# A change to a kernel

A Trainium2 kernel in raw Bass. Each change is traced through the code before it is run; then its result is given, and at the end why.

## The inputs

From the reference program:

~~~python
kernel_name = 'mk_adaln_attn_ffn_d1_seqx_r8_3db5d1'
~~~

The reference program's inputs, by name, type and shape:

~~~text
x: float32 [128, 32, 512]
itok_B_0_15: int32 [128]
itok_B_78_3631: int32 [128]
L0_cond_weights: float32 [16, 32, 32]
L0_attn_Wq: float32 [4096, 512]
L0_attn_Wkr: float32 [512, 512]
L0_attn_Wdk: float32 [512, 512]
L0_attn_Wupk: float32 [512, 512]
L0_attn_Wupv: float32 [1024, 512]
L0_attn_Wo: float32 [512, 4096]
L0_cond2_log_dt: float32 [32]
L0_cond2_C: float32 [32, 64, 2]
L0_cond2_log_A_real: float32 [32, 64]
L0_cond2_A_imag: float32 [32, 64]
L0_cond2_D: float32 [32]
L0_ffn_W: float32 [512, 512]
L0_ffn_b: float32 [512]
L0_ffn_A: float32 [512, 32]
L0_ffn_Bmat: float32 [32, 512]
L0_ffn_LiMEs: float32 [8, 32]
~~~

## The kernel

This version passes the check below. Parts that the changes do not touch are left out, as marked.

~~~python
from contextlib import ExitStack
import math
import numpy as np
import concourse.bass as bass
from concourse import mybir
F32 = mybir.dt.float32
F32R = mybir.dt.float32r
I32 = mybir.dt.int32
ALU = mybir.AluOpType
ACT = mybir.ActivationFunctionType
AX = mybir.AxisListType
P = 128
BATCH, SEQ, DM = 128, 32, 512
TOK = BATCH * SEQ
KB = DM // P
KVH, GRP, HD = 8, 4, 128
CH = 512
BCH = CH // SEQ
QTOK = 1024
NQ = TOK // QTOK
UPQ = KVH * (QTOK // CH)
TPC = CH // P
NST, NSTATE = 16, 64
NE, RANK = 8, 32
# ... lines 25 to 40 left out
C_ID = C_MASK + SEQ
# ... lines 42 to 62 left out
    quarter = np.where(im, 1, 0)
# ... lines 64 to 67 left out
def weights_and_ssm(nc, io, scratch):
    with ExitStack() as ctx:
        def sb(name, shape, dt=F32):
            return ctx.enter_context(nc.sbuf_tensor(name, shape, dt))
        def sem(name):
            return ctx.enter_context(nc.semaphore(name))
        cst = sb("a_cst", [P, C_W])
        wdk = sb("a_wdk", [P, KB, DM])
        wupk = sb("a_wupk", [P, KB, DM])
        wupv = sb("a_wupv", [P, KB, KVH * HD])
        wkr = sb("a_wkr", [P, KB, DM])
        wkv = sb("a_wkv", [P, 2, KVH, 2 * HD])
        condi = sb("a_condi", [NST, BATCH], I32)
        condf = sb("a_condf", [NST, BATCH])
        onehot = sb("a_onehot", [NST, BATCH])
        wcond = sb("a_wcond", [NST, SEQ * SEQ])
        wg = sb("a_wg", [P, SEQ * SEQ])
# ... lines 85 to 93 left out
        ang = sb("a_ang", [P, SEQ, NANG])
        turn = sb("a_turn", [P, SEQ, NANG])
        sn = sb("a_sn", [P, SEQ, NANG])
# ... lines 97 to 101 left out
        zrow = sb("a_zrow", [SEQ, P])
# ... lines 103 to 109 stand in the diff
        folded = sem("a_folded")
# ... lines 111 to 113 left out
        mags, ang_ready, sines = sem("a_mags"), sem("a_ang_ready"), sem("a_sines")
# ... lines 115 to 121 left out
        block = ctx.enter_context(nc.Block())
# ... lines 123 to 139 stand in the diff
                sp.wait_ge(unfolded, 3 * (m + 1))
                sp.wait_ge(roped, m + 1)
                sp.dma_start(scratch["wkv"][m], wkv[:, m % 2, :, :]).then_inc(wkv_out[m % 2], 16)
# ... lines 143 to 151 left out
        def _(pool):
# ... lines 153 to 166 stand in the diff
                act.activation(wkv[:, m % 2, :, 0:HD].rearrange("p h (a r) -> p h a r", a=2)[:, :, :, 32:64],
                               pe[0][:].rearrange("p (h a r) -> p h a r", h=KVH, a=2), ACT.Copy).then_inc(unfolded, 1)
                for j in range(2):
# ... lines 170 to 186 stand in the diff
                        w = wupk[:, c, :] if j == 0 else wupv[:, c, (j - 1) * 512:j * 512]
                        mm = t.matmul(pe[j][:], wdk[:, c, m * P:(m + 1) * P], w, start=c == 0, stop=c == KB - 1)
                    mm.then_inc(folded, 1)
# ... lines 190 to 195 left out
        def _(v):
            done = [0]
            def then(ins):
                done[0] += 1
                ins.then_inc(chain, 1)
                v.wait_ge(chain, done[0])
# ... lines 202 to 242 left out
            for s in range(NSEC):
                a, b = SECO[s], SECO[s] + SECW[s]
                then(v.tensor_scalar(ang[:, :, a:b], ang[:, :, a:b],
                                     cst[:, C_PHASE + NSEC + s:C_PHASE + NSEC + s + 1], None, ALU.add))
            then(v.tensor_scalar(turn[:], ang[:], 1.0 / TWO_PI, MAGIC, ALU.mult, ALU.add))
            then(v.tensor_scalar(turn[:], turn[:], -MAGIC, None, ALU.add))
# ... lines 249 to 255 stand in the diff
                v.tensor_copy(wkv[:, m % 2, :, 0:HD].rearrange("p h (a r) -> p h a r", a=2)[:, :, :, 0:32],
                              wkr[:, m, :].rearrange("p (h a r) -> p h a r", h=KVH, a=2)).then_inc(roped, 1)
# ... lines 258 to 305 left out
def attention(nc, io, scratch):
    with ExitStack() as ctx:
        def sb(name, shape, dt=F32):
            return ctx.enter_context(nc.sbuf_tensor(name, shape, dt))
        def sem(name):
            return ctx.enter_context(nc.semaphore(name))
        cst = sb("b_cst", [P, C_W])
        h_hi, h_lo = sb("h_hi", [P, KB, QTOK], F32R), sb("h_lo", [P, KB, QTOK], F32R)
# ... lines 314 to 326 stand in the diff
        red = sb("b_red", [P, 2, GRP * TPC])
        rcp = sb("b_rcp", [P, GRP * TPC])
        diag = sb("b_diag", [P, TPC, 4, GRP * SEQ])
        o_hi, o_lo = sb("o_hi", [P, GRP, CH], F32R), sb("o_lo", [P, GRP, CH], F32R)
        bdc = sb("b_bdc", [P, QTOK // P, P])
        proj = [ctx.enter_context(nc.psum_tensor(f"proj{i}", [P, 512], F32)) for i in range(3)]
        ps = ctx.enter_context(nc.psum_tensor("scores", [P, 512], F32))
        pv = [ctx.enter_context(nc.psum_tensor(f"pv{i}", [P, 512], F32)) for i in range(2)]
# ... lines 335 to 341 stand in the diff
        h_mm, h_hi_done, h_lo_done = sem("h_mm"), sem("h_hi_done"), sem("h_lo_done")
        proj_done = sem("proj_done")
        swap_done = sem("swap_done")
# ... lines 345 to 350 stand in the diff
        smax = sem("smax")
        exp_done = sem("exp_done")
        diag_done = sem("diag_done")
# ... lines 354 to 388 stand in the diff
            sp.wait_ge(w_lo_done, 3)
            def load_tokens(q):
                for half_ in range(2):
                    sp.dma_start(xt[:, 4 * half_:4 * half_ + 4, :],
                                 io["x_tok"][bass.ds(q * QTOK + half_ * 512, 512), :]
                                 .rearrange("(t p) f -> p t f", p=P)).then_inc(x_in, 16)
                for b in range(4):
# ... lines 396 to 485 stand in the diff
            def out_hi(n):
                for t in range(TPC):
                    act.wait_ge(pv_done, n * 4 + (t - 3))
# ... lines 489 to 520 stand in the diff
                return ap.unsqueeze(2).to_broadcast([P, GRP * TPC, SEQ])
            def softmax_front(n):
                v.wait_ge(scores_done, n)
                v.transpose(sc[:].rearrange("p a k -> p (a k)"), ps[:]).then_inc(turned, 1)
# ... lines 525 to 530 left out
            def softmax_back(n):
# ... lines 532 to 538 left out
                for b in range(4):
                    ins = v.transpose(diag[32 * b:32 * b + 32, :, b, :],
# ... lines 541 to 548 stand in the diff
                    v.wait_ge(o_hi_done, n * 4 + (t - 3))
                    def view(o):
                        return o[:, :, t * P:(t + 1) * P].rearrange("p g (b s) -> p b g s", b=4)
                    v.tensor_tensor(view(o_lo), pv[t % 2][:].rearrange("p (b g s) -> p b g s", b=4, g=GRP),
                                    view(o_hi).bitcast(F32), ALU.subtract).then_inc(o_lo_done, 1)
            def accumulate(n, c):
                for o in range(KB):
# ... lines 556 to 588 stand in the diff
                for k in range(blocks):
                    (l_hi, l_lo), (r_hi, r_lo) = left(k), right(k)
                    t_.matmul(out, l_hi, r_hi, start=k == 0, stop=False)
                    t_.matmul(out, l_hi, r_lo, start=False, stop=False)
                    mm = t_.matmul(out, l_lo, r_hi, start=False, stop=k == blocks - 1)
# ... lines 594 to 619 stand in the diff
                for t in range(TPC):
                    if t >= 2:
# ... lines 622 to 661 stand in the diff
                    if t >= 2:
                        t_.wait_ge(h_lo_done, q * (QTOK // P) + (t - 1))
                    for k in range(KB):
                        mm = t_.matmul(pv[t % 2][:, k * P:(k + 1) * P], xt[:, t, k * P:(k + 1) * P], bdc[:, t, :],
                                       start=True, stop=True)
                    mm.then_inc(h_mm, 1)
# ... lines 668 to 680 stand in the diff
            return ctx.enter_context(nc.sbuf_tensor(name, shape, dt))
        def sem(name):
            return ctx.enter_context(nc.semaphore(name))
        cst = sb("c_cst", [P, C_W])
# ... lines 685 to 688 left out
        lens = sb("c_lens", [P, BATCH])
# ... lines 690 to 701 stand in the diff
        row = sb("c_row", [P, 2, NT])
# ... lines 703 to 705 left out
        bank = [ctx.enter_context(nc.psum_tensor(f"c_ps{i}", [P, 512], F32)) for i in range(8)]
        cst_in, x2_in, par_in, len_in = sem("c_cst_in"), sem("c_x2_in"), sem("c_par_in"), sem("c_len_in")
        toep_in = [sem(f"toep_in{i}") for i in range(HU)]
# ... lines 709 to 721 stand in the diff
        out_done = [sem(f"out_done{i}") for i in range(4)]
# ... lines 723 to 727 left out
        def _(sp):
# ... lines 729 to 738 left out
            with sp.Fori(0, SEQ // HU - 1) as g:
                for i in range(HU):
                    sp.wait_ge(conv_done, g * HU + (i + 1))
                    sp.wait_ge(cst_in, 16)
# ... lines 743 to 750 stand in the diff
            sp.wait_ge(pick_clear, 1)
            sp.dma_start(pick[0:RANK, 0:NE], io["limesT"]).then_inc(pick_in, 16)
            sp.dma_start(pick[RANK:, NE:], io["consts"][0:NE, C_ID:C_ID + NE]).then_inc(pick_in, 16)
# ... lines 754 to 759 left out
            for o in range(KB):
                sp.wait_ge(out_done[o], NCH * 16)
# ... lines 762 to 769 stand in the diff
        @block.tensor
        def _(t_):
            t_.wait_ge(x2_in, KB * 16)
            with t_.Fori(0, SEQ // HU) as g:
                for i in range(HU):
                    t_.wait_ge(toep_in[i], g * 16 + 16)
                    t_.wait_ge(y_done, g * HU + (i + 1))
                    for d in range(KB):
                        mm = t_.matmul(bank[i][:, d * P:].rearrange("p (o b) -> p o b", b=P),
                                       toep[:, i, d * P:(d + 1) * P],
                                       at_position(x2[:, 0:KB - d, :], g * HU + i),
# ... lines 781 to 787 stand in the diff
# ... lines 788 to 802 left out
            def base(c):
                for o in range(KB):
                    t_.wait_ge(base_done, c * KB + (o + 1))
                    for k in range(KB):
# ... lines 807 to 813 stand in the diff
# ... lines 814 to 818 left out
            for i in range(4):
                t_.wait_ge(w_copied, i + 1)
                if i >= 2:
# ... lines 822 to 840 stand in the diff
                    cols = bass.ds(c * (2 * CH) + i * CH, CH)
                    act.activation(zh[0:RANK, cols], bank[4 + i][0:RANK, :], ACT.Copy).then_inc(zh_done, 1)
# ... lines 843 to 845 left out
# ... lines 846 to 851 stand in the diff
            def then(ins):
                done[0] += 1
                ins.then_inc(chain, 1)
                v.wait_ge(chain, done[0])
# ... lines 856 to 876 left out
            def base(c):
                for o in range(KB):
                    v.wait_ge(base_mm, c * KB + (o + 1))
# ... lines 880 to 887 stand in the diff
            then(v.tensor_scalar(big[:, 3, :], big[:, 3, :], 0.5, None, ALU.mult))
            then(v.tensor_scalar(g0[:], gate[:, :, 0:NE], big[:, 3, 0:1], None, ALU.mult))
# ... lines 890 to 904 left out
            then(v.tensor_tensor(g0[:], g0[:], g2[:], ALU.mult))
            then(v.tensor_reduce(row[:, 0, :], g0[:], AX.X, ALU.add))
# ... lines 907 to 912 stand in the diff
            for i in range(4):
                v.wait_ge(mix_mm, i + 1)
# ... lines 915 to 921 stand in the diff
                    v.wait_ge(delta_mm, c * KB + (o + 1))
                    if not first:
# ... lines 924 to 929 left out
def program(nc, io, out):
    scratch = {
        "wg": nc.dram_tensor("wg_scratch", [BATCH, SEQ * SEQ], F32, kind="Internal").ap(),
        "wkv": nc.dram_tensor("wkv_scratch", [KB, P, KVH, 2 * HD], F32, kind="Internal").ap(),
        "kpad": nc.dram_tensor("kpad_scratch", [SEQ, KPAD], F32, kind="Internal").ap(),
        "x2T": nc.dram_tensor("x2T_scratch", [DM, TOK], F32, kind="Internal").ap(),
# ... lines 936 to 946 left out
    tok = x.reshape(TOK, DM)
# ... lines 948 to 963 left out
    arrays, io = {}, {}
# ... lines 965 to 967 left out
        io[name] = nc.dram_tensor(f"in_{name}", a.shape, mybir.dt.from_np(a.dtype), kind="ExternalInput").ap()
# ... lines 969 to 973 left out
~~~

## The check

Each version is built for the chip and then run in the instruction-level simulator with its race detector on. The run must end, and the outputs must be finite and agree with the reference within bounds. A version can fail by a data race, a semaphore race, a deadlock, NaN or inf, wrong values, a read of memory that it has not written, or a refusal by the build. The simulator fills memory that was never written with NaN and refuses most reads of bytes that still belong to an earlier tile. The race detector takes semaphore waits and drains, with what follows from them, as order. Queue order serves between TensorE's matmuls and transposes, except in the row-tile case below; on another engine it does not order a compute instruction's write after an earlier compute instruction's read, whatever the distance. It also counts as data races, when nothing orders them, two engines on one PSUM bank and 32-partition quadrant, reads included; two matmuls from different row tiles of one tiling mode into one bank and quadrant; and two Pool instructions in which different Q7 cores both read or both write the same 16 partitions, the cores being counted from each operand's start partition. A wait on an engine's compute instruction covers its earlier compute instructions. Most reads of SBUF or PSUM bytes last written under another tensor's name are refused, padding included.

## Change 1, to the kernel above

~~~diff
--- before.py
+++ after.py
@@ -103,7 +103,8 @@
         pe = [ctx.enter_context(nc.psum_tensor(f"a_pe{i}", [P, 512], F32)) for i in range(3)]
         pg = ctx.enter_context(nc.psum_tensor("a_pg", [P, 2, 512], F32))
         pk = ctx.enter_context(nc.psum_tensor("a_pk", [P, 2, 512], F32))
-        cst_in, ssm_in, w_in, cond_in = sem("a_cst_in"), sem("a_ssm_in"), sem("a_w_in"), sem("a_cond_in")
+        cst_in, ssm_in, cond_in = sem("a_cst_in"), sem("a_ssm_in"), sem("a_cond_in")
+        wdk_in, wupk_in, wupv_in, wkr_in = (sem(f"a_{x}_in") for x in ("wdk", "wupk", "wupv", "wkr"))
         hot = sem("a_hot")
         gathered = sem("a_gathered")
         wg_ready = sem("a_wg_ready")
@@ -123,17 +124,17 @@
         @block.sync
         def _(sp):
             sp.dma_start(cst[:], io["consts"]).then_inc(cst_in, 16)
+            sp.dma_start(condi[:], io["cond"].partition_broadcast(NST)).then_inc(cond_in, 16)
+            sp.dma_start(wcond[:], io["w_cond"]).then_inc(cond_in, 16)
+            sp.dma_start(wdk[:], io["wdk"].rearrange("(c p) n -> p c n", p=P)).then_inc(wdk_in, 16)
+            sp.dma_start(wupk[:], io["wupkT"].rearrange("(c p) n -> p c n", p=P)).then_inc(wupk_in, 16)
             for n, name in ((0, "log_A_real"), (2, "A_imag"), (3, "C_re"), (4, "C_im")):
                 for half in range(2):
                     sp.dma_start(par[half * NSTATE:(half + 1) * NSTATE, n, :], io[name]).then_inc(ssm_in, 16)
             sp.dma_start(par[:, 1, :], io["log_dt"].partition_broadcast(P)).then_inc(ssm_in, 16)
             sp.dma_start(dskip[:], io["D"].rearrange("(a h) -> a h", a=1)).then_inc(ssm_in, 16)
-            sp.dma_start(condi[:], io["cond"].partition_broadcast(NST)).then_inc(cond_in, 16)
-            sp.dma_start(wcond[:], io["w_cond"]).then_inc(cond_in, 16)
-            sp.dma_start(wdk[:], io["wdk"].rearrange("(c p) n -> p c n", p=P)).then_inc(w_in, 16)
-            sp.dma_start(wupk[:], io["wupkT"].rearrange("(c p) n -> p c n", p=P)).then_inc(w_in, 16)
-            sp.dma_start(wupv[:], io["wupvT"].rearrange("(c p) n -> p c n", p=P)).then_inc(w_in, 16)
-            sp.dma_start(wkr[:], io["wkrT"].rearrange("(c p) n -> p c n", p=P)).then_inc(w_in, 16)
+            sp.dma_start(wupv[:], io["wupvT"].rearrange("(c p) n -> p c n", p=P)).then_inc(wupv_in, 16)
+            sp.dma_start(wkr[:], io["wkrT"].rearrange("(c p) n -> p c n", p=P)).then_inc(wkr_in, 16)
             sp.wait_ge(wg_ready, 2)
             sp.dma_start(scratch["wg"], wg[:]).then_inc(stored, 16)
             for m in range(KB):
@@ -153,14 +154,17 @@
             pool.memset(zrow[:], 0.0).then_inc(zeroed, 1)
         @block.scalar
         def _(act):
+            for j in range(2):
+                act.wait_ge(gathered, j + 1)
+                act.activation(wg[:, j * 512:(j + 1) * 512], pg[:, j, :], ACT.Copy).then_inc(wg_ready, 1)
             act.wait_ge(xy_ready, 1)
             act.activation(tnh[:], xy[:, 0, :], ACT.Tanh, scale=0.5).then_inc(mags, 1)
             act.wait_ge(mag_ready, 1)
             act.activation(mag[:], mag[:], ACT.Exp).then_inc(mags, 1)
-            for j in range(2):
-                act.wait_ge(gathered, j + 1)
-                act.activation(wg[:, j * 512:(j + 1) * 512], pg[:, j, :], ACT.Copy).then_inc(wg_ready, 1)
             for m in range(KB):
+                if m == 2:
+                    act.wait_ge(ang_ready, 1)
+                    act.activation(sn[:], ang[:], ACT.Sin).then_inc(sines, 1)
                 if m >= 2:
                     act.wait_ge(wkv_out[m % 2], 16)
                 act.wait_ge(folded, 3 * m + 1)
@@ -170,17 +174,18 @@
                     act.wait_ge(folded, 3 * m + 2 + j)
                     act.activation(wkv[:, m % 2, 4 * j:4 * j + 4, HD:2 * HD],
                                    pe[1 + j][:].rearrange("p (h d) -> p h d", h=4), ACT.Copy).then_inc(unfolded, 1)
-            act.wait_ge(ang_ready, 1)
-            act.activation(sn[:], ang[:], ACT.Sin).then_inc(sines, 1)
         @block.tensor
         def _(t):
             t.wait_ge(hot, 1)
             for j in range(2):
                 t.matmul(pg[:, j, :], onehot[:], wcond[:, j * 512:(j + 1) * 512],
                          start=True, stop=True).then_inc(gathered, 1)
-            t.wait_ge(w_in, 64)
+            t.wait_ge(wdk_in, 16)
+            t.wait_ge(wupk_in, 16)
             for m in range(KB):
                 for j in range(3):
+                    if m == 0 and j == 1:
+                        t.wait_ge(wupv_in, 16)
                     if m:
                         t.wait_ge(unfolded, 3 * (m - 1) + j + 1)
                     for c in range(KB):
@@ -249,7 +254,7 @@
             then(v.scalar_tensor_tensor(ang[:], turn[:], -TWO_PI, ang[:], ALU.mult, ALU.add))
             then(v.tensor_scalar(ang[:], ang[:], 3.1415925, None, ALU.min))
             v.tensor_scalar(ang[:], ang[:], -3.1415925, None, ALU.max).then_inc(ang_ready, 1)
-            v.wait_ge(w_in, 64)
+            v.wait_ge(wkr_in, 16)
             for m in range(KB):
                 if m >= 2:
                     v.wait_ge(wkv_out[m % 2], 16)
@@ -314,13 +319,14 @@
         acc = sb("b_acc", [P, KB, QTOK])
         wq_hi, wq_lo = (sb(f"wq_{x}", [P, 2, KB, GRP * HD], F32R) for x in ("hi", "lo"))
         wkv_hi, wkv_lo = (sb(f"wkv_{x}", [P, 2, KB, 2 * HD], F32R) for x in ("hi", "lo"))
-        wo_hi, wo_lo = (sb(f"wo_{x}", [P, 2, GRP, DM], F32R) for x in ("hi", "lo"))
+        wo_hi, wo_lo = (sb(f"wo_{x}", [P, GRP, DM], F32R) for x in ("hi", "lo"))
         stage = sb("b_stage", [P, 2, 2, 512])
         work = sb("b_work", [P, GRP * CH + 5 * CH])
         qT = work[:, 0:GRP * CH].rearrange("p (g t) -> p g t", g=GRP)
         swapped = work[:, GRP * CH:GRP * CH + 5 * CH].rearrange("p (i t) -> p i t", i=5)
-        xt = work[:, 0:8 * DM].rearrange("p (t f) -> p t f", t=8)
+        xt = sb("b_xt", [P, QTOK // P, DM])
         kT = sb("b_kT", [P, CH])
+        vT = sb("b_vT", [P, CH])
         v_sb = sb("b_v", [P, TPC, HD])
         sc = sb("b_sc", [P, GRP * TPC, SEQ])
         pr = sb("b_pr", [P, GRP * TPC, SEQ])
@@ -335,7 +341,8 @@
         po = [ctx.enter_context(nc.psum_tensor(f"po{i}", [P, 512], F32)) for i in range(2)]
         cst_in = sem("b_cst_in")
         x_in, bdc_in = sem("x_in"), sem("bdc_in")
-        acc_in, acc_out = sem("acc_in"), sem("acc_out")
+        acc_in = [sem("acc_in0"), sem("acc_in1")]
+        acc_out = [sem("acc_out0"), sem("acc_out1")]
         stage_in = [sem("stage_in0"), sem("stage_in1")]
         w_hi_done, w_lo_done = sem("w_hi_done"), sem("w_lo_done")
         cleared = sem("b_cleared")
@@ -345,6 +352,8 @@
         cos_done = sem("cos_done")
         sin_done = sem("sin_done")
         rope_done = sem("rope_done")
+        vT_done = sem("vT_done")
+        v_mm = sem("v_mm")
         v_done = sem("v_done")
         scores_done = sem("scores_done")
         turned = sem("turned")
@@ -354,35 +363,49 @@
         pv_done, o_hi_done, o_lo_done = sem("pv_done"), sem("o_hi_done"), sem("o_lo_done")
         wo_done, acc_done = sem("wo_done"), sem("acc_done")
         block = ctx.enter_context(nc.Block())
-        SLOT = {i: i % 3 for i in range(6)}
+        Q0, Q1, Q2, KEYS, VALUES, Q3 = range(6)
+        ROPED = (Q0, Q1, Q2, KEYS, Q3)
         ropes = {"q": (cst[:, C_ROPE:C_ROPE + SEQ], cst[:, C_ROPE + SEQ:C_ROPE + 2 * SEQ]),
                  "k": (cst[:, C_ROPE + 2 * SEQ:C_ROPE + 3 * SEQ], cst[:, C_ROPE + 3 * SEQ:C_ROPE + 4 * SEQ])}
+        def head(i):
+            return 3 if i == Q3 else i
         def target(i):
-            return kT[:] if i == 3 else qT[:, min(i, 3), :]
+            return kT[:] if i == KEYS else qT[:, head(i), :]
         def by_position(ap):
             return ap.rearrange("p (b s) -> p b s", s=SEQ)
         def table(i, which):
-            return ropes["k" if i == 3 else "q"][which].unsqueeze(1).to_broadcast([P, BCH, SEQ])
-        PIECES = [(wq_hi, wq_lo, 0), (wq_hi, wq_lo, 2), (wkv_hi, wkv_lo, 0), (wo_hi, wo_lo, 0), (wo_hi, wo_lo, 2)]
-        def half(tensor, w, k0, j):
-            if tensor in (wkv_hi, wkv_lo):
-                return tensor[:, w, 2 * j:2 * j + 2, :].rearrange("p k n -> p (k n)")
-            return tensor[:, w, k0 + j, :]
-        def quarter(eng, q, prologue, step, finish):
-            prologue(q)
-            step(0, q * UPQ, (4 * q, 1, (0, 1)))
-            with eng.Fori(0, 3) as j:
-                n0 = q * UPQ + j * 4
-                pair = q * 4 + j
-                step(1, n0 + 1, (pair, 1, (2, 3, 4)))
-                step(2, n0 + 2, (pair + 1, 0, (0, 1)))
-                step(3, n0 + 3, (pair + 1, 0, (2, 3, 4)))
-                step(4, n0 + 4, (pair + 1, 1, (0, 1)))
-            n0 = q * UPQ
-            step(13, n0 + 13, (q * 4 + 3, 1, (2, 3, 4)))
-            step(14, n0 + 14, None)
-            step(15, n0 + 15, None)
-            finish(n0 + 16)
+            return ropes["k" if i == KEYS else "q"][which].unsqueeze(1).to_broadcast([P, BCH, SEQ])
+        QA, QB, OA, OB, KV = range(5)
+        FIRST_PIECES = ((0, QA, 0), (1, QB, 0), (2, KV, 0))
+        def pieces(w, second):
+            kinds = (KV,) if second else (QA, QB, OA, OB)
+            return [(5 * w + 3 + kind, kind, 1 - w) for kind in kinds]
+        def half(kind, part, w, j):
+            if kind == KV:
+                return (wkv_hi, wkv_lo)[part][:, w, 2 * j:2 * j + 2, :].rearrange("p k n -> p (k n)")
+            if kind in (OA, OB):
+                return (wo_hi, wo_lo)[part][:, 2 * (kind - OA) + j, :]
+            return (wq_hi, wq_lo)[part][:, w, 2 * kind + j, :]
+        def prev(n):
+            return not isinstance(n, int) or n > 0
+        def listed(u, last):
+            every = pieces((u // 2) % 2, u % 2 == 1)
+            return [x for x in every if x[1] in (OA, OB)] if last else every
+        def schedule(eng, mix, step, finish):
+            def middle(q, last):
+                with eng.Fori(0, 3) as j:
+                    for u in range(1, 5):
+                        step(u, q * UPQ + j * 4 + u, q * 4 + j + u // 4, q, False)
+                for u in range(13, 16):
+                    step(u, q * UPQ + u, q * 4 + 3, q, last and u >= 14)
+            mix(0)
+            step(0, 0, 0, 0, False)
+            with eng.Fori(0, NQ - 1) as q:
+                middle(q, False)
+                mix(q + 1)
+                step(0, q * UPQ + UPQ, q * 4 + 4, q + 1, False)
+            middle(NQ - 1, True)
+            finish(NQ * UPQ)
         @block.sync
         def _(sp):
             sp.dma_start(cst[:], io["consts"]).then_inc(cst_in, 16)
@@ -396,90 +419,104 @@
                     sp.dma_start(bdc[32 * b:32 * b + 32, :, 32 * b:32 * b + 32],
                                  scratch["wg"].rearrange("(t b) (c d) -> b c t d", b=4, c=SEQ)
                                  [b, :, bass.ds(q * (QTOK // P), QTOK // P), :]).then_inc(bdc_in, 16)
-            def load_sums(start):
-                sp.dma_start(acc[:], io["xT"].rearrange("(o p) t -> p o t", p=P)[:, :, bass.ds(start, QTOK)])\
-                  .then_inc(acc_in, 16)
-            def load_weights(q):
-                with sp.Fori(0, KVH // 2) as pair:
-                    for w in range(2):
-                        for piece in range(5):
-                            sp.wait_ge(w_lo_done, (q * 4 + pair) * 20 + (10 * w + 2 * piece + 1))
-                            sp.wait_ge(cst_in, 16)
-                            dst = stage[:, (w + piece) % 2, :, :]
-                            if piece < 2:
-                                src = io["wqT"].rearrange("(k p) (m n) -> p k m n", p=P, n=GRP * HD)[
-                                    :, 2 * piece:2 * piece + 2, bass.ds(pair * 2 + w, 1), :]
-                                dst = dst.unsqueeze(2)
-                            elif piece == 2:
-                                src = scratch["wkv"].rearrange("k p h n -> p k h n")[:, :, bass.ds(pair * 2 + w, 1), :]
-                                dst = dst.rearrange("p a (k n) -> p (a k) n", k=2).unsqueeze(2)
-                            else:
-                                src = io["woT"].rearrange("(h g p) o -> p h g o", p=P, g=GRP)[
-                                    :, bass.ds(pair * 2 + w, 1), 2 * (piece - 3):2 * (piece - 3) + 2, :]
-                                dst = dst.unsqueeze(1)
-                            sp.dma_start(dst, src).then_inc(stage_in[(w + piece) % 2], 16)
-            def store_sums(q):
-                sp.wait_ge(acc_done, (q + 1) * (4 * UPQ))
+            def load_sums(c, start):
+                sp.dma_start(acc[:, :, c * CH:(c + 1) * CH],
+                             io["xT"].rearrange("(o p) t -> p o t", p=P)[:, :, bass.ds(start, CH)])\
+                  .then_inc(acc_in[c], 16)
+            def store_sums(q, c):
+                sp.wait_ge(acc_done, q * (4 * UPQ) + (4 * (UPQ - 1 + c) + 1))
                 sp.wait_ge(cst_in, 16)
-                sp.dma_start(scratch["x2T"].rearrange("(o p) t -> p o t", p=P)[:, :, bass.ds(q * QTOK, QTOK)], acc[:])\
-                  .then_inc(acc_out, 16)
+                sp.dma_start(scratch["x2T"].rearrange("(o p) t -> p o t", p=P)[:, :, bass.ds(q * QTOK + c * CH, CH)],
+                             acc[:, :, c * CH:(c + 1) * CH]).then_inc(acc_out[c], 16)
+            def load_piece(pair, place, kind, own, following):
+                sp.wait_ge(w_lo_done, pair * 20 + (2 * place + 1))
+                sp.wait_ge(cst_in, 16)
+                dst = stage[:, place % 2, :, :]
+                if kind in (QA, QB):
+                    src = io["wqT"].rearrange("(k p) (m n) -> p k m n", p=P, n=GRP * HD)[
+                        :, 2 * kind:2 * kind + 2, bass.ds(following, 1), :]
+                    dst = dst.unsqueeze(2)
+                elif kind == KV:
+                    src = scratch["wkv"].rearrange("k p h n -> p k h n")[:, :, bass.ds(following, 1), :]
+                    dst = dst.rearrange("p a (k n) -> p (a k) n", k=2).unsqueeze(2)
+                else:
+                    g = 2 * (kind - OA)
+                    src = io["woT"].rearrange("(h g p) o -> p h g o", p=P, g=GRP)[:, bass.ds(own, 1), g:g + 2, :]
+                    dst = dst.unsqueeze(1)
+                sp.dma_start(dst, src).then_inc(stage_in[place % 2], 16)
+            def load_pair(pair, in_quarter, after, last):
+                for w in range(2):
+                    own = in_quarter * 2 + w
+                    for second in range(2):
+                        for place, kind, _ in pieces(w, second):
+                            if not (last and w and kind in (QA, QB, KV)):
+                                load_piece(pair, place, kind, own, after if w else in_quarter * 2 + 1)
+            def load_quarter(q, last):
+                with sp.Fori(0, 3) as p:
+                    load_pair(q * 4 + p, p, p * 2 + 2, False)
+                if not last:
+                    sp.wait_ge(h_mm, q * (QTOK // P) + QTOK // P)
+                    sp.wait_ge(cst_in, 16)
+                    load_tokens(q + 1)
+                load_pair(q * 4 + 3, 3, 0, last)
+                for c in range(2):
+                    store_sums(q, c)
+                    if not last:
+                        sp.wait_ge(acc_out[c], q * 16 + 16)
+                        sp.wait_ge(cst_in, 16)
+                        load_sums(c, q * QTOK + (QTOK + c * CH))
             load_tokens(0)
-            load_sums(0)
+            for place, kind, _ in FIRST_PIECES[:2]:
+                load_piece(0, place, kind, 0, 0)
+            for c in range(2):
+                load_sums(c, c * CH)
+            load_piece(0, *FIRST_PIECES[2][:2], 0, 0)
             with sp.Fori(0, NQ - 1) as q:
-                load_weights(q)
-                sp.wait_ge(scores_done, (q + 1) * UPQ)
-                sp.wait_ge(cst_in, 16)
-                load_tokens(q + 1)
-                store_sums(q)
-                sp.wait_ge(acc_out, (q + 1) * 16)
-                sp.wait_ge(cst_in, 16)
-                load_sums(q * QTOK + QTOK)
-            load_weights(NQ - 1)
-            store_sums(NQ - 1)
-            sp.wait_ge(acc_out, NQ * 16)
+                load_quarter(q, False)
+            load_quarter(NQ - 1, True)
+            for c in range(2):
+                sp.wait_ge(acc_out[c], NQ * 16)
         @block.gpsimd
         def _(pool):
             pool.memset(diag[:], 0.0).then_inc(w_lo_done, 1)
             pool.memset(bdc[:], 0.0).then_inc(w_lo_done, 1)
             pool.memset(stage[:], 0.0).then_inc(w_lo_done, 1)
             pool.wait_ge(cst_in, 16)
-            def split(load):
-                pair, w, pieces = load
-                for piece in pieces:
-                    hi, lo, k0 = PIECES[piece]
+            def split(pair, listed):
+                for place, kind, w in listed:
                     for j in range(2):
-                        pool.wait_ge(w_hi_done, pair * 20 + (10 * w + 2 * piece + j + 1))
-                        pool.tensor_tensor(half(lo, w, k0, j), stage[:, (w + piece) % 2, j, :],
-                                           half(hi, w, k0, j).bitcast(F32), ALU.subtract).then_inc(w_lo_done, 1)
-            def step(u, n, load):
-                for i in range(5):
-                    pool.wait_ge(swap_done, n * 5 + (i + 1))
-                    s = by_position(swapped[:, i, :])
+                        pool.wait_ge(w_hi_done, pair * 20 + (2 * place + j + 1))
+                        pool.tensor_tensor(half(kind, 1, w, j), stage[:, place % 2, j, :],
+                                           half(kind, 0, w, j).bitcast(F32), ALU.subtract).then_inc(w_lo_done, 1)
+            def step(u, n, pair, q, last):
+                for r, i in enumerate(ROPED):
+                    pool.wait_ge(swap_done, n * 5 + (r + 1))
+                    s = by_position(swapped[:, r, :])
                     pool.tensor_tensor(s, s, table(i, 1), ALU.mult).then_inc(sin_done, 1)
-                    pool.wait_ge(sin_done, n * 5 + (i + 1))
-                    pool.wait_ge(cos_done, n * 5 + (i + 1))
-                    pool.tensor_tensor(target(i), target(i), swapped[:, i, :], ALU.add).then_inc(rope_done, 1)
-                if load:
-                    split(load)
-            def prologue(q):
-                split((q * 4, 0, range(5)))
-            with pool.Fori(0, NQ) as q:
-                quarter(pool, q, prologue, step, lambda n: None)
+                    pool.wait_ge(sin_done, n * 5 + (r + 1))
+                    pool.wait_ge(cos_done, n * 5 + (r + 1))
+                    pool.tensor_tensor(target(i), target(i), swapped[:, r, :], ALU.add).then_inc(rope_done, 1)
+                split(pair, listed(u, last))
+            def mix(q):
+                if isinstance(q, int):
+                    split(0, FIRST_PIECES)
+            schedule(pool, mix, step, lambda n: None)
         @block.scalar
         def _(act):
             act.wait_ge(cst_in, 16)
-            def split(load):
-                pair, w, pieces = load
-                for piece in pieces:
-                    hi, lo, k0 = PIECES[piece]
-                    act.wait_ge(stage_in[(w + piece) % 2], pair * 80 + 16 * ((5 * w + piece) // 2 + 1))
+            def split(pair, listed, n):
+                for place, kind, w in listed:
+                    act.wait_ge(stage_in[place % 2], pair * 80 + 16 * (place // 2 + 1))
+                    if kind == OA and prev(n):
+                        act.wait_ge(wo_done, n * 4)
                     for j in range(2):
-                        act.activation(half(hi, w, k0, j), stage[:, (w + piece) % 2, j, :], ACT.Copy)\
+                        act.activation(half(kind, 0, w, j), stage[:, place % 2, j, :], ACT.Copy)\
                            .then_inc(w_hi_done, 1)
             def swap(i, n):
                 act.wait_ge(proj_done, n * 6 + (i + 1))
-                act.activation(swapped[0:64, i, :], proj[SLOT[i]][64:128, :], ACT.Copy)
-                act.activation(swapped[64:128, i, :], proj[SLOT[i]][0:64, :], ACT.Copy).then_inc(swap_done, 1)
+                r = ROPED.index(i)
+                act.activation(swapped[0:64, r, :], proj[i % 3][64:128, :], ACT.Copy)
+                act.activation(swapped[64:128, r, :], proj[i % 3][0:64, :], ACT.Copy).then_inc(swap_done, 1)
             def exps(n):
                 act.wait_ge(smax, n * 6 - 3)
                 act.activation(pr[:], sc[:], ACT.Exp, scale=SCALE).then_inc(exp_done, 1)
@@ -489,32 +526,34 @@
                     act.activation(o_hi[:, :, t * P:(t + 1) * P].rearrange("p g (b s) -> p b g s", b=4),
                                    pv[t % 2][:].rearrange("p (b g s) -> p b g s", b=4, g=GRP), ACT.Copy)\
                        .then_inc(o_hi_done, 1)
-            def step(u, n, load):
-                swap(0, n)
-                if u:
+            def step(u, n, pair, q, last):
+                swap(Q0, n)
+                if prev(n):
                     exps(n)
-                for i in (1, 2, 3):
+                for i in (Q1, Q2, KEYS):
                     swap(i, n)
-                if u:
+                act.wait_ge(proj_done, n * 6 + (VALUES + 1))
+                act.activation(vT[:], proj[VALUES % 3][:], ACT.Copy).then_inc(vT_done, 1)
+                if prev(n):
                     out_hi(n)
-                swap(4, n)
-                act.wait_ge(proj_done, n * 6 + 6)
-                act.activation(v_sb[:], proj[2][:].rearrange("p (t d) -> p t d", t=TPC), ACT.Copy).then_inc(v_done, 1)
-                if load:
-                    split(load)
-            def prologue(q):
+                swap(Q3, n)
+                act.wait_ge(v_mm, n + 1)
+                act.activation(v_sb[:], ps[:].rearrange("p (t d) -> p t d", t=TPC), ACT.Copy).then_inc(v_done, 1)
+                split(pair, listed(u, last), n)
+            def mix(q):
                 for t in range(QTOK // P):
                     act.wait_ge(h_mm, q * (QTOK // P) + (t + 1))
                     act.activation(h_hi[:, :, t * P:(t + 1) * P], pv[t % 2][:].rearrange("p (k t) -> p k t", k=KB),
                                    ACT.Copy).then_inc(h_hi_done, 1)
-                split((q * 4, 0, range(5)))
+                if isinstance(q, int):
+                    split(0, FIRST_PIECES, 0)
             def finish(n):
                 exps(n)
                 out_hi(n)
-            with act.Fori(0, NQ) as q:
-                quarter(act, q, prologue, step, finish)
+            schedule(act, mix, step, finish)
         @block.vector
         def _(v):
+            v.memset(red[:], 0.0).then_inc(acc_done, 1)
             v.wait_ge(cst_in, 16)
             mask = cst[:, C_MASK:C_MASK + SEQ].unsqueeze(1).to_broadcast([P, GRP * TPC, SEQ])
             def per_row(ap):
@@ -541,8 +580,8 @@
                                       pr[32 * b:32 * b + 32, :, :].rearrange("p (t g) k -> p t (g k)", t=TPC))
                 ins.then_inc(diag_done, 1)
             def cosine(i, n):
-                v.wait_ge(swap_done, n * 5 + (i + 1))
-                v.tensor_tensor(by_position(target(i)), by_position(proj[SLOT[i]][:]), table(i, 0), ALU.mult)\
+                v.wait_ge(swap_done, n * 5 + (ROPED.index(i) + 1))
+                v.tensor_tensor(by_position(target(i)), by_position(proj[i % 3][:]), table(i, 0), ALU.mult)\
                  .then_inc(cos_done, 1)
             def out_lo(n):
                 for t in range(TPC):
@@ -556,33 +595,33 @@
                     v.wait_ge(wo_done, n * 4 + (o - 3))
                     a = acc[:, o, c * CH:(c + 1) * CH]
                     v.tensor_tensor(a, a, po[o % 2][:], ALU.add).then_inc(acc_done, 1)
-            def step(u, n, load):
-                if u:
+            def step(u, n, pair, q, last):
+                if prev(n):
                     softmax_front(n)
-                cosine(0, n)
-                if u:
+                cosine(Q0, n)
+                if prev(n):
                     softmax_back(n)
-                for i in (1, 2, 3):
+                for i in (Q1, Q2, KEYS):
                     cosine(i, n)
-                if u:
+                if prev(n):
                     out_lo(n)
-                cosine(4, n)
-                if u:
+                cosine(Q3, n)
+                if prev(n):
+                    if u in (1, 2):
+                        v.wait_ge(acc_in[(u - 1) % 2], q * 16 + 16)
                     accumulate(n, (u - 1) % 2)
-            def prologue(q):
+            def mix(q):
                 for t in range(QTOK // P):
                     v.wait_ge(h_hi_done, q * (QTOK // P) + (t + 1))
                     h = slice(t * P, (t + 1) * P)
                     v.tensor_tensor(h_lo[:, :, h], pv[t % 2][:].rearrange("p (k t) -> p k t", k=KB),
                                     h_hi[:, :, h].bitcast(F32), ALU.subtract).then_inc(h_lo_done, 1)
-                v.wait_ge(acc_in, q * 16 + 16)
             def finish(n):
                 softmax_front(n)
                 softmax_back(n)
                 out_lo(n)
                 accumulate(n, 1)
-            with v.Fori(0, NQ) as q:
-                quarter(v, q, prologue, step, finish)
+            schedule(v, mix, step, finish)
         @block.tensor
         def _(t_):
             def product(out, left, right, blocks):
@@ -594,26 +633,27 @@
                 return mm
             def item(i, u, n):
                 w, c = (u // 2) % 2, u % 2
-                if i >= 3:
-                    t_.wait_ge(cos_done, n * 5 + (i - 2))
-                elif u and i < 2:
-                    t_.wait_ge(cos_done, n * 5 + (i - 1))
-                elif u:
-                    t_.wait_ge(v_done, n)
+                if i >= KEYS:
+                    t_.wait_ge(cos_done, n * 5 + (i - KEYS + 1))
+                elif prev(n) and i == Q0:
+                    t_.wait_ge(cos_done, n * 5 - 1)
+                elif prev(n) and i == Q1:
+                    t_.wait_ge(vT_done, n)
+                elif prev(n):
+                    t_.wait_ge(cos_done, n * 5)
                 tok = slice(c * CH, (c + 1) * CH)
-                if i == 5:
-                    for t in range(TPC):
-                        tt = slice(c * CH + t * P, c * CH + (t + 1) * P)
-                        mm = product(proj[2][:, t * HD:(t + 1) * HD],
-                                     lambda k: (h_hi[:, k, tt], h_lo[:, k, tt]),
-                                     lambda k: (wkv_hi[:, w, k, HD:], wkv_lo[:, w, k, HD:]), KB)
-                else:
-                    wh, wl = (wkv_hi, wkv_lo) if i == 3 else (wq_hi, wq_lo)
-                    cols = slice(0, HD) if i == 3 else slice(min(i, 3) * HD, min(i, 3) * HD + HD)
-                    mm = product(proj[SLOT[i]][:],
-                                 lambda k: (wh[:, w, k, cols], wl[:, w, k, cols]),
-                                 lambda k: (h_hi[:, k, tok], h_lo[:, k, tok]), KB)
-                mm.then_inc(proj_done, 1)
+                wh, wl = (wkv_hi, wkv_lo) if i in (KEYS, VALUES) else (wq_hi, wq_lo)
+                m = {KEYS: 0, VALUES: 1}.get(i, head(i))
+                cols = slice(m * HD, (m + 1) * HD)
+                product(proj[i % 3][:], lambda k: (wh[:, w, k, cols], wl[:, w, k, cols]),
+                        lambda k: (h_hi[:, k, tok], h_lo[:, k, tok]), KB).then_inc(proj_done, 1)
+            def turn_values(n):
+                t_.wait_ge(vT_done, n + 1)
+                if prev(n):
+                    t_.wait_ge(turned, n)
+                for t in range(TPC):
+                    mm = t_.transpose(ps[:, t * HD:(t + 1) * HD], vT[:, t * P:(t + 1) * P], cst[:, C_ID:C_ID + P])
+                mm.then_inc(v_mm, 1)
             def values(n):
                 t_.wait_ge(diag_done, n)
                 t_.wait_ge(v_done, n)
@@ -622,40 +662,41 @@
                         t_.wait_ge(o_lo_done, n * 4 + (t - 5))
                     t_.matmul(pv[t % 2][:], v_sb[:, t, :], diag[:, t, :, :].rearrange("p b s -> p (b s)"),
                               start=True, stop=True).then_inc(pv_done, 1)
-            def output(u, n, w, first):
-                t_.wait_ge(o_lo_done, n * 4)
-                if first:
-                    t_.wait_ge(w_lo_done, n * 5 + 8)
-                for o in range(KB):
-                    if u > 1 or o > 1:
-                        t_.wait_ge(acc_done, n * 4 + (max(o - 1, 0) - 4))
+            def output(n, first, blocks):
+                if 0 in blocks:
+                    t_.wait_ge(o_lo_done, n * 4)
+                    if first:
+                        t_.wait_ge(w_lo_done, n * 5 + 12)
+                for o in blocks:
+                    t_.wait_ge(acc_done, n * 4 + (max(o - 1, 0) - 3))
                     cols = slice(o * P, (o + 1) * P)
                     product(po[o % 2][:],
-                            lambda g: (wo_hi[:, w, g, cols], wo_lo[:, w, g, cols]),
+                            lambda g: (wo_hi[:, g, cols], wo_lo[:, g, cols]),
                             lambda g: (o_hi[:, g, :], o_lo[:, g, :]), GRP).then_inc(wo_done, 1)
-            def scores(u, n):
+            def scores(n):
                 t_.wait_ge(rope_done, n * 5 + 5)
-                if u:
-                    t_.wait_ge(turned, n)
+                t_.wait_ge(v_done, n + 1)
                 for b in range(BCH):
                     s = slice(b * SEQ, (b + 1) * SEQ)
                     r = 32 * (b % 4)
                     mm = t_.matmul(ps[r:r + 32, (b // 4) * P:(b // 4 + 1) * P].rearrange("p (g s) -> p g s", g=GRP),
                                    kT[:, s], qT[:, :, s], start=True, stop=True)
                 mm.then_inc(scores_done, 1)
-            def step(u, n, load):
+            def step(u, n, pair, q, last):
                 if u % 2 == 0:
                     t_.wait_ge(w_lo_done, n * 5 + 9)
-                for i in range(4):
+                for i in (Q0, Q1, Q2, KEYS, VALUES):
                     item(i, u, n)
-                if u:
+                if prev(n):
                     values(n)
-                item(4, u, n)
-                item(5, u, n)
-                if u:
-                    output(u, n, ((u - 1) // 2) % 2, u % 2 == 1)
-                scores(u, n)
-            def prologue(q):
+                item(Q3, u, n)
+                if prev(n):
+                    output(n, u % 2 == 1, range(0, KB - 1))
+                turn_values(n)
+                if prev(n):
+                    output(n, u % 2 == 1, [KB - 1])
+                scores(n)
+            def mix(q):
                 t_.wait_ge(bdc_in, q * 64 + 64)
                 t_.wait_ge(x_in, q * 32 + 32)
                 for t in range(QTOK // P):
@@ -668,13 +709,13 @@
                 t_.wait_ge(h_lo_done, q * (QTOK // P) + QTOK // P)
             def finish(n):
                 values(n)
-                output(UPQ, n, 1, False)
-            with t_.Fori(0, NQ) as q:
-                quarter(t_, q, prologue, step, finish)
+                output(n, False, range(KB))
+            schedule(t_, mix, step, finish)
 def ssm_and_ffn(nc, io, scratch, out):
     NCH = TOK // CH
     ANCH = TOK // 2
     NT = ANCH // P
+    EARLY = 2
     HU = 4
     with ExitStack() as ctx:
         def sb(name, shape, dt=F32):
@@ -690,12 +731,15 @@
         keep = sb("c_keep", [P, KB, BATCH])
         wT = sb("c_wT", [P, KB, DM])
         wza = sb("c_wza", [P, KB, RANK + NE])
-        bmat = sb("c_bmat", [P, DM])
+        bmat = sb("c_bmat", [3 * RANK, DM])
+        b_split = sb("c_b_split", [3 * RANK, DM], F32R)
+        b_hi = sb("c_b_hi", [2 * RANK, DM], F32R)
+        z_split = sb("c_z_split", [3 * RANK, TOK], F32R)
         limes = sb("c_limes", [NE, RANK])
         pick = sb("c_pick", [RANK + NE, 2 * NE])
         bias = sb("c_bias", [P, KB])
         bias8 = sb("c_bias8", [RANK + NE, 1])
-        zh = sb("c_zh", [P, TOK])
+        zh = sb("c_zh", [RANK + NE, TOK])
         gate = sb("c_gate", [P, NT, 2 * NE])
         g0, g1, g2 = (sb(f"c_g{i}", [P, NT, NE]) for i in range(3))
         top = sb("c_top", [P, NT, 8])
@@ -709,13 +753,14 @@
         conv_done, y_done = sem("conv_done"), sem("y_done")
         keep_done = sem("keep_done")
         zh_mm, zh_done = sem("zh_mm"), sem("zh_done")
-        padded = sem("padded")
         pick_clear, pick_in = sem("pick_clear"), sem("pick_in")
         gate_mm, gate_done = sem("gate_mm"), sem("gate_done")
         peak_local, peak_all = sem("peak_local"), sem("peak_all")
         g_exp_in, g_exp = sem("g_exp_in"), sem("g_exp")
         chain = sem("c_chain")
         w_ready, w_turned, w_copied = sem("w_ready"), sem("w_turned"), sem("w_copied")
+        b_done, z_hi_done = sem("b_done"), sem("z_hi_done")
+        z_dup_done, z_lo_done = sem("z_dup_done"), sem("z_lo_done")
         mix_mm, mix_done = sem("mix_mm"), sem("mix_done")
         base_mm, base_done = sem("base_mm"), sem("base_done")
         delta_mm, fin_done = sem("delta_mm"), sem("fin_done")
@@ -743,8 +788,8 @@
                     load_toeplitz(g * HU + (HU + i), i)
             sp.dma_start(wT[:], io["wT"].rearrange("(k p) n -> p k n", p=P)).then_inc(par_in, 16)
             sp.dma_start(wza[:], io["wza"].rearrange("(k p) n -> p k n", p=P)).then_inc(par_in, 16)
-            sp.wait_ge(padded, 2)
-            sp.dma_start(bmat[0:RANK, :], io["bmat"]).then_inc(par_in, 16)
+            for i in range(3):
+                sp.dma_start(bmat[i * RANK:(i + 1) * RANK, :], io["bmat"]).then_inc(par_in, 16)
             sp.dma_start(limes[:], io["limes"]).then_inc(par_in, 16)
             sp.dma_start(bias[:], io["bias"]).then_inc(par_in, 16)
             sp.dma_start(bias8[RANK:, :], io["bias8"].rearrange("(p a) -> p a", a=1)).then_inc(par_in, 16)
@@ -762,8 +807,6 @@
         @block.gpsimd
         def _(pool):
             pool.memset(pick[:], 0.0).then_inc(pick_clear, 1)
-            pool.memset(zh[:], 0.0).then_inc(padded, 1)
-            pool.memset(bmat[:], 0.0).then_inc(padded, 1)
             pool.wait_ge(peak_local, 1)
             pool.partition_all_reduce(big[:, 1, :], big[:, 0, :], P, bass.bass_isa.ReduceOp.max)\
                 .then_inc(peak_all, 1)
@@ -781,7 +824,7 @@
                                        start=d == 0, stop=d == KB - 1)
                     mm.then_inc(conv_done, 1)
             t_.wait_ge(y_done, HU + SEQ)
-            t_.wait_ge(par_in, 6 * 16)
+            t_.wait_ge(par_in, 8 * 16)
             def low_rank(c, first):
                 for i in range(2):
                     if not first:
@@ -807,7 +850,7 @@
                         mm = t_.matmul(bank[o][:], wT[:, k, o * P:(o + 1) * P], yT[:, k, bass.ds(c * CH, CH)],
                                        start=k == 0, stop=k == KB - 1)
                     mm.then_inc(base_mm, 1)
-            with t_.Fori(0, NCH // 2) as c:
+            with t_.Fori(0, EARLY) as c:
                 base(c)
             t_.wait_ge(w_ready, 1)
             for i in range(4):
@@ -822,19 +865,20 @@
                     t_.wait_ge(mix_done, i - 1)
                 t_.matmul(bank[4 + i % 2][0:RANK, :], limes[:], wgt[:, i * 512:(i + 1) * 512],
                           start=True, stop=True).then_inc(mix_mm, 1)
-            with t_.Fori(NCH // 2, NCH) as c:
+            with t_.Fori(EARLY, NCH) as c:
                 base(c)
-            t_.wait_ge(mix_done, 4)
+            t_.wait_ge(b_done, 1)
+            t_.wait_ge(z_dup_done, 4)
+            t_.wait_ge(z_lo_done, 4)
             t_.wait_ge(base_done, KB + NCH * KB)
             with t_.Fori(0, NCH) as c:
                 for o in range(KB):
                     t_.wait_ge(fin_done, c * KB + (o + 1))
-                    t_.matmul(bank[o][:], bmat[:, o * P:(o + 1) * P], zh[:, bass.ds(c * CH, CH)],
+                    t_.matmul(bank[o][:], b_split[:, o * P:(o + 1) * P], z_split[:, bass.ds(c * CH, CH)],
                               start=True, stop=True).then_inc(delta_mm, 1)
         @block.scalar
         def _(act):
-            act.wait_ge(par_in, 6 * 16)
-            act.wait_ge(padded, 2)
+            act.wait_ge(par_in, 8 * 16)
             with act.Fori(0, NCH // 2) as c:
                 for i in range(2):
                     act.wait_ge(zh_mm, c * 2 + (i + 1))
@@ -846,6 +890,11 @@
             act.activation(g1[:], g0[:], ACT.Exp).then_inc(g_exp, 1)
             act.wait_ge(g_exp_in, 2)
             act.activation(g2[:], g1[:], ACT.Exp, scale=-2.0).then_inc(g_exp, 1)
+            for i in range(4):
+                cols = slice(i * 1024, (i + 1) * 1024)
+                act.wait_ge(mix_done, i + 1)
+                act.activation(z_split[0:RANK, cols], zh[0:RANK, cols], ACT.Copy).then_inc(z_hi_done, 1)
+                act.activation(z_split[RANK:2 * RANK, cols], zh[0:RANK, cols], ACT.Copy).then_inc(z_dup_done, 1)
         @block.vector
         def _(v):
             done = [0]
@@ -880,8 +929,11 @@
                     xs = x2[:, o, bass.ds(c * CH, CH)]
                     v.scalar_tensor_tensor(xs, bank[o][:], bias[:, o:o + 1], xs, ALU.add, ALU.add)\
                      .then_inc(base_done, 1)
-            with v.Fori(0, NCH // 2) as c:
-                base(c)
+            for i in (0, 2):
+                then(v.tensor_copy(b_split[i * RANK:(i + 1) * RANK, :], bmat[i * RANK:(i + 1) * RANK, :]))
+            then(v.tensor_copy(b_hi[RANK:2 * RANK, :], bmat[RANK:2 * RANK, :]))
+            v.tensor_tensor(b_split[RANK:2 * RANK, :], bmat[RANK:2 * RANK, :], b_hi[RANK:2 * RANK, :].bitcast(F32),
+                            ALU.subtract).then_inc(b_done, 1)
             v.wait_ge(peak_all, 1)
             then(v.tensor_scalar(big[:, 2, :], big[:, 1, :], 1e-6, None, ALU.max))
             then(v.reciprocal(big[:, 3, :], big[:, 2, :]))
@@ -907,6 +959,8 @@
             then(v.tensor_scalar(row[:, 0, :], row[:, 0, :], 1e-9, None, ALU.add))
             then(v.reciprocal(row[:, 1, :], row[:, 0, :]))
             v.tensor_tensor(g0[:], g0[:], per_token(row[:, 1, :]), ALU.mult).then_inc(w_ready, 1)
+            with v.Fori(0, EARLY) as c:
+                base(c)
             for i in range(4):
                 v.wait_ge(w_turned, i + 1)
                 v.tensor_copy(wgt[:, i * 512:(i + 1) * 512], bank[6 + i % 2][0:NE, :]).then_inc(w_copied, 1)
@@ -915,7 +969,12 @@
                 z = zh[0:RANK, i * 1024:(i + 1) * 1024].rearrange("p (a s) -> p a s", s=2)
                 v.scalar_tensor_tensor(z, z, 0.5, bank[4 + i % 2][0:RANK, :].unsqueeze(2).to_broadcast([RANK, 512, 2]),
                                        ALU.mult, ALU.mult).then_inc(mix_done, 1)
-            with v.Fori(NCH // 2, NCH) as c:
+            for i in range(4):
+                cols = slice(i * 1024, (i + 1) * 1024)
+                v.wait_ge(z_hi_done, i + 1)
+                v.tensor_tensor(z_split[2 * RANK:, cols], zh[0:RANK, cols], z_split[0:RANK, cols].bitcast(F32),
+                                ALU.subtract).then_inc(z_lo_done, 1)
+            with v.Fori(EARLY, NCH) as c:
                 base(c)
             def last_sum(c, first):
                 for o in range(KB):
~~~

### Trace

**Step 1, the hunks in order.**
- Weights phase: `w_in` becomes four semaphores and SP loads are reordered. ACT copies `pg` first, and its Sin moves to `m == 2`.
- Attention storage: `wo_hi/lo` are single-slot, `xt` gets its own tensor, and `vT` is new. `acc_in/acc_out` are per chunk; `vT_done` and `v_mm` are new.
- Attention order: six items use `proj[i % 3]`. `pieces`, `listed` and `schedule` replace `PIECES` and `quarter`.
- SP: chunked sums, `load_piece`, `load_pair`, `load_quarter`.
- Pool, ACT, DVE, PE: place-based splits, values turned through `ps`, `acc_done` raised by one, `wo_done` wait before OA.
- FFN: `b_split`, `b_hi`, `z_split`; `zh` and `bmat` shrink; `padded` goes; `par_in` target is 8*16; base loops use `EARLY`.

**Step 2, weights phase.** Does Sin at `m == 2` block anything? DVE increments `ang_ready` before its `wkr` loop, and SP's stores for m=0 and 1 need only `unfolded` and `roped`. PE waits `wdk_in`, `wupk_in`, then `wupv_in` before j=1. ACT now needs `gathered` before `xy_ready`. Where DVE raises `hot` lies in left-out lines, so that order is not judged.

**Step 3, attention space.** In KiB: h 32, acc 16, wq 32, wkv 16, wo 16, stage 8, work 18, xt 16, kT/vT/v 6, sc/pr 4, diag 8, o 16, bdc 4: 192 plus `cst` and small tensors. `xt` adds 16, `wo` gives back 16, and `vT` adds 2. Growth is only 2 KiB.

**Step 4, projection banks.** The order Q0,Q1,Q2,KEYS,VALUES,Q3 uses banks 0,1,2,0,1,2. KEYS waits `cos_done` 5n+1, VALUES 5n+2, Q3 5n+3. The next Q0 waits 5n-1 (KEYS), Q1 `vT_done` n, Q2 5n. Each cosine waits its `swap_done`, so ACT and DVE are apart on a bank. These waits cover every former reader.

**Step 5, `ps` and values.** Can the transposes overwrite unread scores? `t_.wait_ge(turned, n)` stands first. ACT reads after `v_mm` n+1, and scores wait `v_done` n+1. The `v_sb` overwrite follows `v_mm`, which PE issues after `values(n)`. `vT` is rewritten only after the earlier `v_mm`. The transpose takes fp32 SBUF inputs into PSUM, with K=128.

**Step 6, sums.** `acc_done` starts at 1 from the `red` memset. At n=1 output waits 1,1,2,3 for o=0..3, and block 2 needs block 0 added, which gives 2. The chunk 0 store for q=0 waits 61 = 1+4*15; chunk 1 waits 65. DVE waits `acc_in[0]` at u=1 and `acc_in[1]` at u=2. Mix rewrites `pv` after `o_lo_done` n*4 has been waited, and `load_tokens(q+1)` waits for all eight `h_mm` of the quarter.

**Step 7, place counting, first trips.** `pieces(0, False)` gives places 3,4,5,6; u=1 gives 7; u=2 gives 8,9,10,11; u=3 gives 12. Apart from the first three, a pair takes ten places and 20 increments. Pool's three memsets make the base 3. SP waits `w_lo_done, pair * 20 + (2 * place + 1)`: place 2 waits 5 = 3+2, so place 0 has been consumed. PE waits 9 at n=0 (3+6), 19 at n=2 (3+16), 29 at n=4 (3+26). Output at n=1 waits 17 = 3+14, places 0..6. ACT's `stage_in` target advances 80 per pair for five places of each parity. The steady state is sound, and OA is guarded by `wo_done, n * 4`.

**Step 8, place counting, last pair.** Do the constants survive where pieces are dropped? `load_quarter(NQ - 1, True)` calls `load_pair(15, 3, 0, True)`. For w=0 places 3..7 are loaded. For w=1 the line `if not (last and w and kind in (QA, QB, KV))` skips places 8, 9 and 12, and issues places 10 and 11. On the consumers `step(14, 62, 15, 3, True)` uses `listed`, keeping only OA and OB, also places 10 and 11.

Places consumed before this: 3 first ones, 15*10 from pairs 0 to 14, and 5 from pair 15, making 158. So `w_lo_done` = 3 + 316 = 319. SP's wait for place 10 is 15*20 + 2*10 + 1 = 321. The two missing increments would have come from place 8, which nobody loads or splits. Place 10 is therefore never issued.

Could something else raise the semaphore? Pool's next increments belong to place 10 itself and need `w_hi_done` >= 300+21 = 321, while ACT has made 316. ACT first waits `stage_in[0]` >= 15*80 + 16*6 = 1296. Even-parity loads so far are 15*5 + 4 = 79, or 1264. All three engines are held.

**Step 9, how it propagates.** PE passes step 14 (62*5+9 = 319). In step 15 output has `first` true and waits `w_lo_done` 63*5+12 = 327, which cannot arrive. Even ignoring the order of the waits, OA and OB alone would give only 319+4 = 323. ACT is stuck in its split at step 14, so step 15's swaps do not come either. PE therefore stalls already at KEYS of step 15, waiting for `cos_done`. SP never reaches the last `store_sums`.

**Step 10, FFN, briefly.** `par_in` counts wT, wza, three bmat, limes, bias, bias8: eight. `b_split` rows hold hi, lo, hi and `z_split` rows hold hi, hi, lo, which form the three wanted products. PE waits `b_done`, `z_dup_done` 4 and `z_lo_done` 4. DVE's own order against the bmat loads passes through left-out gate lines. Base work moved after `w_ready` does not starve PE, whose `base(1)` merely waits. The fault in step 8 comes earlier in any case.

**Step 11, weighing.** Banks, `ps`, sums and the steady split counts close. The last pair omits two places while the later places keep absolute targets, so SP, ACT and Pool wait for increments that no instruction makes, on every schedule. The forecast is a hang in the last quarter of attention, at its unit 14.

Verdict before the run: it deadlocks (chance of passing: 3 in 100).

### Result

The version deadlocked.

~~~text
DeadlockException: Deadlock detected!
simulate(): machine quiescent with 57 timeline(s) still parked — deadlock:
  core 0 I-1712: parked on SemWait { wait: SyncWait { sync_type: semaphore, id: 135, ant_name: Some("w_hi_done"), wait_mode: sem_ge_imm, wait_value: Some(321), wait_reg: None }, receive_overhead_ns: 35 }
  core 0 I-2764: parked on SemWait { wait: SyncWait { sync_type: semaphore, id: 133, ant_name: Some("stage_in0"), wait_mode: sem_ge_imm, wait_value: Some(1296), wait_reg: None }, receive_overhead_ns: 4 }
  core 0 I-3935: parked on SemWait { wait: SyncWait { sync_type: semaphore, id: 142, ant_name: Some("swap_done"), wait_mode: sem_ge_imm, wait_value: Some(316), wait_reg: None }, receive_overhead_ns: 7 }
[cut]
~~~

## Trying a fix

Step 8 found this fault: Pool's `w_hi_done` wait for 321 and ACT's `stage_in0` wait for 1296 both belong to place 10. The `swap_done` wait for 316 is 63*5+1, step 15 held behind them. This repair closes the places of the last pair and lowers step 15's 327.

~~~diff
--- before.py
+++ after.py
@@ -391,5 +391,5 @@
         def listed(u, last):
             every = pieces((u // 2) % 2, u % 2 == 1)
-            return [x for x in every if x[1] in (OA, OB)] if last else every
+            return [(place - 2, kind, s) for place, kind, s in every if kind in (OA, OB)] if last else every
         def schedule(eng, mix, step, finish):
             def middle(q, last):
@@ -449,7 +449,6 @@
                     own = in_quarter * 2 + w
                     for second in range(2):
-                        for place, kind, _ in pieces(w, second):
-                            if not (last and w and kind in (QA, QB, KV)):
-                                load_piece(pair, place, kind, own, after if w else in_quarter * 2 + 1)
+                        for place, kind, _ in listed(2 * w + second, last and w == 1):
+                            load_piece(pair, place, kind, own, after if w else in_quarter * 2 + 1)
             def load_quarter(q, last):
                 with sp.Fori(0, 3) as p:
@@ -667,5 +666,5 @@
                     t_.wait_ge(o_lo_done, n * 4)
                     if first:
-                        t_.wait_ge(w_lo_done, n * 5 + 12)
+                        t_.wait_ge(w_lo_done, n * 5 + first)
                 for o in blocks:
                     t_.wait_ge(acc_done, n * 4 + (max(o - 1, 0) - 3))
@@ -692,5 +691,5 @@
                 item(Q3, u, n)
                 if prev(n):
-                    output(n, u % 2 == 1, range(0, KB - 1))
+                    output(n, u % 2 == 1 and (8 if last else 12), range(0, KB - 1))
                 turn_values(n)
                 if prev(n):
~~~

OA and OB of the last pair become places 8 and 9, with unchanged slot parity. SP then waits for 317 and 319, ACT for 1280 on each stage semaphore, Pool for 317 to 320, and PE in step 15 for 323; all are reached. Storage does not change, and earlier pairs keep their numbers. The remaining risk is a second fault in the final phase, which the hang hid and whose gate lines are partly left out. Chance of passing: 83 in 100.

The patched version passed the check.

The run confirms that numbering OA and OB of the last pair as places 8 and 9, together with PE's target of 323, lets the program end with outputs in bounds; no hidden fault showed in the final phase. It does not test the four hunks singly, and the patched version was not run on a chip. The patch cures the fault, adds no order, and gives up no part of the change: QA, QB and KV stay dropped there.

## Why change 1 failed

A wait for at least a count is satisfiable only if the increments that can be made without help from what it holds back reach that count. The rule comes from the code's own arithmetic: targets computed from place numbers stand for increments only while the places are consecutive.

Before the change, the loader went through `for piece in range(5)` for both values of `w` in every pair, and the splitters took the same ten pieces, so no place number was skipped.

A chip would hang too: the Trainium skill's page "Debugging Trainium Hangs" lists unsatisfiable semaphore waits as a cause (chip not run).

The trace in hindsight. The trace's forecast was right, and step 8 decided it: its counts for SP, ACT and Pool recount correctly, and the message bears out those of ACT and Pool. Step 9's missing swaps fit the third printed wait. Step 9's second shortfall, PE's 327 with only 323 reachable, is real but hidden behind the first; the patched version waits for 323. Step 11 counts two omitted places; the last pair omits three, 8, 9 and 12, of which only 8 and 9 come before OA and OB. Step 2 left the place of `hot` open and step 10 the gate lines; the patched version keeps both parts, so the simulator found no fault there.

To carry over. When pieces are dropped from any trip of a pipeline whose waits are computed from place numbers, recount the loader's, splitters' and consumer's targets for the pieces that remain, because each skipped place also removes its increments.
